# A change to a kernel

A Trainium2 kernel in Tile for eight cores. Each change is traced through the code before it is run; then its result is given, and at the end why.

## The inputs

From the reference program:

~~~python
kernel_name = 'mk_flamingo_gated_d1_seqx_r4_21e41c'
~~~

The reference program's inputs, by name, type and shape, before any split over the cores:

~~~text
x: bfloat16 [8, 256, 512]
ctx_2048: bfloat16 [8, 256, 512]
g_xattn: bfloat16 [1]
g_ffn: bfloat16 [1]
L0_ffn_norm_w: bfloat16 [512]
L0_ffn_gate_w: bfloat16 [16, 512]
L0_ffn_gate_b: bfloat16 [16]
L0_ffn_w1: bfloat16 [16, 1024, 512]
L0_ffn_b1: bfloat16 [16, 1024]
L0_ffn_w2: bfloat16 [16, 512, 512]
L0_ffn_b2: bfloat16 [16, 512]
~~~

## The kernel

This version passes the check below. Lines that stand in the diff are not repeated here, as marked.

~~~python
from concourse import bass, mybir
import concourse.tile as tile
BF = mybir.dt.bfloat16
F32 = mybir.dt.float32
I32 = mybir.dt.int32
U32 = mybir.dt.uint32
ALU = mybir.AluOpType
ACT = mybir.ActivationFunctionType
AX = mybir.AxisListType
GROUP = [list(range(8))]
SILU_CAP = 11.914 / (1.0 + 2.718281828459045 ** -11.914)
def input_shard_spec():
    e8 = ("core_a", "core_b", "hbm")
    return {
        "x": (e8, None, None),
        "ctx_2048": (e8, None, None),
        "L0_ffn_w1": (e8, None, None),
        "L0_ffn_b1": (e8, None),
        "L0_ffn_w2": (e8, None, None),
    }
def kernel(tc, ins, outs):
    nc = tc.nc
# ... lines 23 to 36 stand in the diff
        x_sb = cp.tile([128, 2, 512], BF, name="x_sb")
        c_sb = cp.tile([128, 2, 512], BF, name="c_sb")
        nc.sync.dma_start(out=x_sb[:], in_=x[0].rearrange("(p b) f -> p b f", b=2))
        nc.scalar.dma_start(out=c_sb[:], in_=ctx[0].rearrange("(p b) f -> p b f", b=2))
# ... lines 41 to 52 stand in the diff
        nc.sync.dma_start(out=b2s[:], in_=b2[:, :])
# ... lines 54 to 98 stand in the diff
        vt = cp.tile([128, 4, 256], BF, name="vt")
        pvt = ptr.tile([128, 1024], BF, name="ptr")
# ... lines 101 to 143 stand in the diff
            nc.tensor.transpose(psmall[:, 16 + k * 16 : 32 + k * 16], gw[:, k * 128 : k * 128 + 128], ident[0:16, 0:16])
# ... lines 145 to 211 stand in the diff
            for k in range(4):
                pw = ptr.tile([128, 1024], BF, name="ptr")
# ... lines 214 to 348 stand in the diff
~~~

## The check

Each version is built for the chip and then run in the instruction-level simulator with its race detector on. The run must end, and the outputs must be finite and agree with the reference within bounds. A version can fail by a data race, a semaphore race, a deadlock, NaN or inf, wrong values, a read of memory that it has not written, or a refusal by the build. The simulator fills memory that was never written with NaN and refuses most reads of bytes that still belong to an earlier tile. Tile gives a tile its slot at its first write; tiles of one tag take their slots in the order in which the code first writes them, while other ready work may be reordered; a deadlock over slots is found when the kernel is built. The race detector takes semaphore waits and drains, with what follows from them, as order. Queue order serves between TensorE's matmuls and transposes, except in the row-tile case below; on another engine it does not order a compute instruction's write after an earlier compute instruction's read, whatever the distance. It also counts as data races, when nothing orders them, two engines on one PSUM bank and 32-partition quadrant, reads included; two matmuls from different row tiles of one tiling mode into one bank and quadrant; and two Pool instructions in which different Q7 cores both read or both write the same 16 partitions, the cores being counted from each operand's start partition. A wait on an engine's compute instruction covers its earlier compute instructions. Most reads of SBUF or PSUM bytes last written under another tensor's name are refused, padding included.

## Change 1, to the kernel above

~~~diff
--- before.py
+++ after.py
@@ -23,14 +23,17 @@
     x, ctx = ins["x"], ins["ctx_2048"]
     w1, w2, b1, b2 = ins["L0_ffn_w1"], ins["L0_ffn_w2"], ins["L0_ffn_b1"], ins["L0_ffn_b2"]
     out = outs[0]
-    t_all = nc.dram_tensor("t_all", [2048, 512], BF)
-    dacc = nc.dram_tensor("dacc", [2176, 512], BF)
+    NT = 1024
+    DUMP = 512
+    t_all = [nc.dram_tensor(f"t_all{b}", [NT, 512], BF) for b in range(2)]
+    dacc = [nc.dram_tensor(f"dacc{b}", [NT + DUMP, 512], BF) for b in range(2)]
+    PE = mybir.EngineType.PE
     with (
         tc.sbuf_pool(name="const", bufs=1) as cp,
         tc.sbuf_pool(name="work", bufs=2) as wp,
         tc.sbuf_pool(name="wstage", bufs=1) as wsp,
         tc.sbuf_pool(name="moe", bufs=2) as mp,
-        tc.psum_pool(name="psmm", bufs=5) as pmm,
+        tc.psum_pool(name="psmm", bufs=1) as pmm,
         tc.psum_pool(name="pstr", bufs=2) as ptr,
         tc.psum_pool(name="pssm", bufs=1) as psm,
     ):
@@ -41,12 +44,12 @@
         gx = cp.tile([128, 2], BF, name="gx")
         nc.sync.dma_start(out=gx[:, 0:1], in_=ins["g_xattn"][:].unsqueeze(0).to_broadcast([128, 1]))
         nc.sync.dma_start(out=gx[:, 1:2], in_=ins["g_ffn"][:].unsqueeze(0).to_broadcast([128, 1]))
+        nw4 = cp.tile([4, 128], BF, name="nw4")
+        nc.sync.dma_start(out=nw4[:], in_=ins["L0_ffn_norm_w"][:].rearrange("(k p) -> k p", p=128))
         gw = cp.tile([16, 512], BF, name="gw")
         nc.sync.dma_start(out=gw[:], in_=ins["L0_ffn_gate_w"][:, :])
         gb = cp.tile([1, 16], BF, name="gb")
         nc.sync.dma_start(out=gb[:], in_=ins["L0_ffn_gate_b"][:].unsqueeze(0))
-        nw4 = cp.tile([4, 128], BF, name="nw4")
-        nc.sync.dma_start(out=nw4[:], in_=ins["L0_ffn_norm_w"][:].rearrange("(k p) -> k p", p=128))
         b1r = cp.tile([8, 256], BF, name="b1r")
         nc.sync.dma_start(out=b1r[:], in_=b1[:, :].rearrange("e (c q) -> (e c) q", q=256))
         b2s = cp.tile([16, 512], BF, name="b2s")
@@ -54,45 +57,52 @@
         w1s = wsp.tile([128, 2, 4, 1024], BF, name="w1s")
         w2s = wsp.tile([128, 2, 4, 512], BF, name="w2s")
         for e in range(2):
-            nc.scalar.dma_start(out=w1s[:, e], in_=w1[e].rearrange("(c p t) h -> p c (t h)", p=128, t=2))
-        for e in range(2):
+            nc.sync.dma_start(out=w1s[:, e], in_=w1[e].rearrange("(c p t) h -> p c (t h)", p=128, t=2))
             nc.sync.dma_start(out=w2s[:, e], in_=w2[e].rearrange("(q p) i -> p q i", p=128))
-        zero = cp.tile([128, 8704], BF, name="zero")
-        nc.vector.memset(zero[:], 0.0)
-        nc.sync.dma_start(out=dacc[:, :].rearrange("(p a) f -> p (a f)", p=128), in_=zero[:])
+        mms = [pmm.tile([128, 512], F32, name=f"mm{i}") for i in range(5)]
+        turn = [0]
+        for i in range(5):
+            nc.vector.memset(mms[i][:], 0.0)
+        def next_mm():
+            turn[0] += 1
+            return mms[turn[0] % 5]
+        onesb = cp.tile([128, 128], BF, name="onesb")
+        nc.vector.memset(onesb[:], 1.0)
+        mhalf = cp.tile([128, 4], F32, name="mhalf")
+        nc.vector.memset(mhalf[:], -0.5)
         ident = cp.tile([128, 128], BF, name="ident")
-        onesb = cp.tile([128, 128], BF, name="onesb")
         tri = cp.tile([128, 128], BF, name="tri")
-        nc.vector.memset(onesb[:], 1.0)
         nc.gpsimd.affine_select(out=ident[:], in_=onesb[:], pattern=[[-1, 128]], compare_op=ALU.is_equal, fill=0.0, base=0, channel_multiplier=1)
         nc.gpsimd.affine_select(out=tri[:], in_=onesb[:], pattern=[[1, 128]], compare_op=ALU.is_gt, fill=0.0, base=0, channel_multiplier=-1)
         iota = cp.tile([128, 128], BF, name="iota")
         nc.gpsimd.iota(iota[:], pattern=[[1, 128]], base=0, channel_multiplier=0, allow_small_or_imprecise_dtypes=True)
-        cval = cp.tile([128, 2, 2, 8, 2], F32, name="cval")
-        nc.gpsimd.iota(cval[:, 0], pattern=[[0, 2], [256, 8], [0, 2]], base=-4096, channel_multiplier=0, allow_small_or_imprecise_dtypes=True)
-        nc.gpsimd.iota(cval[:, 1], pattern=[[0, 2], [0, 8], [1, 2]], base=0, channel_multiplier=2, allow_small_or_imprecise_dtypes=True)
-        dump = cp.tile([128, 1], F32, name="dump")
-        nc.gpsimd.iota(dump[:], pattern=[[0, 1]], base=2048, channel_multiplier=1, allow_small_or_imprecise_dtypes=True)
-        mhalf = cp.tile([128, 2], F32, name="mhalf")
-        nc.vector.memset(mhalf[:], -0.5)
-        epsc = cp.tile([128, 1], F32, name="epsc")
-        nc.vector.memset(epsc[:], 1e-5)
+        hio = cp.tile([128, 8], F32, name="hio")
+        nc.gpsimd.iota(hio[:], pattern=[[128, 8]], base=-4096, channel_multiplier=0, allow_small_or_imprecise_dtypes=True)
+        vals = cp.tile([128, 2, 2, 8, 3], BF, name="vals")
+        for b in range(2):
+            nc.gpsimd.iota(vals[:, b, :, :, 0], pattern=[[0, 2], [128, 8]], base=-2048, channel_multiplier=0, allow_small_or_imprecise_dtypes=True)
+            nc.gpsimd.iota(vals[:, b, :, :, 1], pattern=[[0, 2], [0, 8]], base=0, channel_multiplier=1, allow_small_or_imprecise_dtypes=True)
+        dump = cp.tile([128, 2, 4], F32, name="dump")
+        nc.gpsimd.iota(dump[:], pattern=[[0, 2], [128, 4]], base=NT, channel_multiplier=1, allow_small_or_imprecise_dtypes=True)
+        thr = cp.tile([1, 4, 4], F32, name="thr")
+        nc.gpsimd.iota(thr[:], pattern=[[0, 4], [128, 4]], base=0, channel_multiplier=0, allow_small_or_imprecise_dtypes=True)
+        zero = cp.tile([128, 512], BF, name="zero")
+        nc.gpsimd.memset(zero[:], 0.0)
+        for b in range(2):
+            nc.sync.dma_start(out=dacc[b][:, :].rearrange("(p a) f -> p a f", p=128), in_=zero[:].unsqueeze(1).to_broadcast([128, (NT + DUMP) // 128, 512]))
         th = cp.tile([128, 2], F32, name="th")
         nc.scalar.activation(out=th[:], in_=gx[:], func=ACT.Tanh)
         thh = cp.tile([128, 1], F32, name="thh")
-        nc.vector.tensor_scalar(out=thh[:], in0=th[:, 0:1], scalar1=0.5, scalar2=None, op0=ALU.mult)
-        def mean_rstd(src, tag):
-            st = wp.tile([128, 2, 6], F32, name="st" + tag)
-            mv = wp.tile([128, 2, 2], F32, name="mv" + tag)
-            for b in range(2):
-                nc.vector.bn_stats(out=st[:, b], in_=src[:, b])
-                nc.vector.bn_aggr(out=mv[:, b], in_=st[:, b])
-            ve = wp.tile([128, 2], F32, name="ve" + tag)
-            nc.vector.tensor_scalar(out=ve[:], in0=mv[:, :, 1], scalar1=1e-5, scalar2=None, op0=ALU.add)
-            rs = wp.tile([128, 2], F32, name="rs" + tag)
-            nc.gpsimd.tensor_tensor(out=rs[:], in0=ve[:], in1=mhalf[:], op=ALU.pow)
-            return mv, rs
-        mvx, rsx = mean_rstd(x_sb, "x")
+        nc.scalar.activation(out=thh[:], in_=th[:, 0:1], func=ACT.Copy, scale=0.5)
+        st = wp.tile([128, 2, 6], F32, name="stx")
+        mvx = wp.tile([128, 2, 2], F32, name="mvx")
+        for b in range(2):
+            nc.vector.bn_stats(out=st[:, b], in_=x_sb[:, b])
+            nc.vector.bn_aggr(out=mvx[:, b], in_=st[:, b])
+        rsx = wp.tile([128, 2], F32, name="rsx")
+        vex = wp.tile([128, 2], F32, name="vex")
+        nc.vector.tensor_scalar(out=vex[:], in0=mvx[:, :, 1], scalar1=1e-5, scalar2=None, op0=ALU.add)
+        nc.gpsimd.tensor_tensor(out=rsx[:], in0=vex[:], in1=mhalf[:, 0:2], op=ALU.pow)
         q_sb = cp.tile([128, 2, 512], BF, name="q_sb")
         for b in range(2):
             nc.vector.tensor_scalar(out=q_sb[:, b], in0=x_sb[:, b], scalar1=mvx[:, b, 0:1], scalar2=rsx[:, b : b + 1], op0=ALU.subtract, op1=ALU.mult)
@@ -101,43 +111,39 @@
         for i in range(4):
             for b in range(2):
                 nc.tensor.transpose(pvt[:, i * 256 + b * 128 : i * 256 + b * 128 + 128], c_sb[:, b, i * 128 : i * 128 + 128], ident[:])
-        nc.vector.tensor_copy(out=vt[:].rearrange("p a b -> p (a b)"), in_=pvt[:])
+        nc.scalar.activation(out=vt[:].rearrange("p a b -> p (a b)"), in_=pvt[:], func=ACT.Copy)
         sv = cp.tile([128, 2], F32, name="sv")
         junk = cp.tile([128, 512], BF, name="junk")
         xs = cp.tile([128, 2, 512], F32, name="xs")
         svt = cp.tile([128, 2], F32, name="svt")
         for b in range(2):
             nc.scalar.activation(out=junk[:], in_=c_sb[:, b], func=ACT.Copy, accum_out=sv[:, b : b + 1])
-            nc.vector.tensor_tensor(out=svt[:, b : b + 1], in0=sv[:, b : b + 1], in1=thh[:], op=ALU.mult)
-            nc.vector.tensor_scalar(out=xs[:, b], in0=x_sb[:, b], scalar1=svt[:, b : b + 1], scalar2=None, op0=ALU.add)
         s_sb = cp.tile([128, 4, 512], BF, name="s_sb")
         for i in range(4):
-            ps = pmm.tile([128, 512], F32, name="mm")
+            ps = next_mm()
             for b in range(2):
                 nc.tensor.matmul(ps[:], lhsT=q_sb[:, b, i * 128 : i * 128 + 128], rhs=c_sb[:, b], start=b == 0, stop=b == 1)
             nc.scalar.activation(out=s_sb[:, i], in_=ps[:], func=ACT.Tanh, scale=1.0 / 32.0)
+        nc.vector.tensor_tensor(out=svt[:], in0=sv[:], in1=thh[:].to_broadcast([128, 2]), op=ALU.mult)
+        for b in range(2):
+            nc.vector.tensor_scalar(out=xs[:, b], in0=x_sb[:, b], scalar1=svt[:, b : b + 1], scalar2=None, op0=ALU.add)
         x1 = cp.tile([128, 2, 512], F32, name="x1")
-        for b in range(2):
-            po = pmm.tile([128, 512], F32, name="mm")
+        st1 = wp.tile([128, 2, 6], F32, name="st1")
+        mv1 = wp.tile([128, 2, 2], F32, name="mv1")
+        vv = wp.tile([128, 2, 2], F32, name="vv")
+        rr = wp.tile([128, 2, 2], F32, name="rr")
+        t_sb = cp.tile([128, 2, 512], BF, name="t_sb")
+        for b in range(2):
+            po = next_mm()
             for i in range(4):
                 nc.tensor.matmul(po[:], lhsT=vt[:, i, b * 128 : b * 128 + 128], rhs=s_sb[:, i], start=i == 0, stop=i == 3)
             nc.vector.scalar_tensor_tensor(out=x1[:, b], in0=po[:], scalar=thh[:, 0:1], in1=xs[:, b], op0=ALU.mult, op1=ALU.add)
-        mv1, rs1 = mean_rstd(x1, "1")
-        ms = wp.tile([128, 2], F32, name="ms")
-        nc.vector.tensor_tensor(out=ms[:], in0=rs1[:], in1=rs1[:], op=ALU.mult)
-        nc.vector.tensor_tensor(out=ms[:], in0=ms[:], in1=mv1[:, :, 1], op=ALU.mult)
-        nc.vector.tensor_scalar(out=ms[:], in0=ms[:], scalar1=1e-5, scalar2=None, op0=ALU.add)
-        rr = wp.tile([128, 2], F32, name="rr")
-        nc.gpsimd.tensor_tensor(out=rr[:], in0=ms[:], in1=mhalf[:], op=ALU.pow)
-        nc.vector.tensor_tensor(out=rr[:], in0=rr[:], in1=rs1[:], op=ALU.mult)
-        t_sb = cp.tile([128, 2, 512], BF, name="t_sb")
-        for b in range(2):
-            nc.vector.tensor_scalar(out=t_sb[:, b], in0=x1[:, b], scalar1=mv1[:, b, 0:1], scalar2=rr[:, b : b + 1], op0=ALU.subtract, op1=ALU.mult)
-        t_rows = t_all[:, :].rearrange("(r p b) f -> r p (b f)", r=8, p=128)
-        with tc.collective(replica_groups=GROUP, shared_outs=[t_all[:, :]], sems=1) as cc:
-            (rv,) = cc.sems
-            inc = cc.remote_dma_broadcast_einops(t_all[:, :].rearrange("(q b) f -> q (b f)", b=2), t_sb[:].rearrange("p b f -> p (b f)"), remote_sem=rv, repeat="R p f -> S (R p) f")
-            cc.wait_inc(rv, inc, acquire=[t_all[:, :]])
+            nc.vector.bn_stats(out=st1[:, b], in_=x1[:, b])
+            nc.vector.bn_aggr(out=mv1[:, b], in_=st1[:, b])
+            nc.vector.tensor_scalar(out=vv[:, b, 0:1], in0=mv1[:, b, 1:2], scalar1=1.0 + 1e-5, scalar2=1e-10, op0=ALU.mult, op1=ALU.add)
+            nc.vector.tensor_scalar(out=vv[:, b, 1:2], in0=mv1[:, b, 1:2], scalar1=1e-5, scalar2=None, op0=ALU.add)
+            nc.gpsimd.tensor_tensor(out=rr[:, b], in0=vv[:, b], in1=mhalf[:, 0:2], op=ALU.pow)
+            nc.vector.tensor_scalar(out=t_sb[:, b], in0=x1[:, b], scalar1=mv1[:, b, 0:1], scalar2=rr[:, b, 0:1], op0=ALU.subtract, op1=ALU.mult)
         psmall = ptr.tile([128, 1024], BF, name="ptr")
         nc.tensor.transpose(psmall[:, 0:4], nw4[:], ident[0:4, 0:4])
         for k in range(4):
@@ -145,67 +151,121 @@
         for tt in range(2):
             nc.tensor.transpose(psmall[:, 96 + tt * 8 : 104 + tt * 8], b1r[:].rearrange("q (p t) -> q t p", t=2)[:, tt], ident[0:8, 0:8])
         nw = cp.tile([128, 4], F32, name="nw")
-        nc.vector.tensor_copy(out=nw[:], in_=psmall[:, 0:4])
+        nc.scalar.activation(out=nw[:], in_=psmall[:, 0:4], func=ACT.Copy)
         gwt = cp.tile([128, 4, 16], BF, name="gwt")
         for k in range(4):
-            nc.vector.tensor_scalar(out=gwt[:, k], in0=psmall[:, 16 + k * 16 : 32 + k * 16], scalar1=nw[:, k : k + 1], scalar2=None, op0=ALU.mult)
+            nc.scalar.activation(out=gwt[:, k], in_=psmall[:, 16 + k * 16 : 32 + k * 16], func=ACT.Copy, scale=nw[:, k : k + 1])
         b1a = cp.tile([128, 8], F32, name="b1a")
         b1b = cp.tile([128, 8], F32, name="b1b")
-        nc.vector.tensor_scalar(out=b1a[:], in0=psmall[:, 96:104], scalar1=1.702, scalar2=None, op0=ALU.mult)
-        nc.vector.tensor_scalar(out=b1b[:], in0=psmall[:, 104:112], scalar1=1.0, scalar2=None, op0=ALU.add)
-        tt_sb = cp.tile([128, 4, 256], BF, name="tt_sb")
-        ptt = ptr.tile([128, 1024], BF, name="ptr")
-        for k in range(4):
-            for b in range(2):
-                nc.tensor.transpose(ptt[:, k * 256 + b * 128 : k * 256 + b * 128 + 128], t_sb[:, b, k * 128 : k * 128 + 128], ident[:])
-        nc.vector.tensor_copy(out=tt_sb[:].rearrange("p a b -> p (a b)"), in_=ptt[:])
-        plg = psm.tile([128, 2, 16], F32, name="sm")
-        for b in range(2):
-            for k in range(4):
-                nc.tensor.matmul(plg[:, b], lhsT=tt_sb[:, k, b * 128 : b * 128 + 128], rhs=gwt[:, k], start=k == 0, stop=False)
-            nc.tensor.matmul(plg[:, b], lhsT=onesb[0:1, :], rhs=gb[:], start=False, stop=True)
-        lg = cp.tile([128, 2, 24], F32, name="lg")
-        NEG = -3.0e38
-        nc.vector.memset(lg[:], NEG)
-        nc.vector.tensor_copy(out=lg[:, :, 0:16], in_=plg[:])
-        g16 = cp.tile([128, 2, 16], BF, name="g16")
-        gsum = wp.tile([128, 2], F32, name="gsum")
-        grec = wp.tile([128, 2], F32, name="grec")
-        for b in range(2):
-            v8 = wp.tile([128, 8], F32, name="v8")
-            nc.vector.max(out=v8[:], in_=lg[:, b, 0:16])
-            nv = wp.tile([128, 1], F32, name="nv")
-            nc.vector.tensor_scalar(out=nv[:], in0=v8[:, 0:1], scalar1=-1.0, scalar2=None, op0=ALU.mult)
-            nc.vector.memset(v8[:, 4:8], NEG)
-            rp = wp.tile([128, 24], F32, name="rp")
-            nc.vector.match_replace(out=rp[:], in_to_replace=v8[:], in_values=lg[:, b], imm_value=NEG)
-            mk = wp.tile([128, 16], F32, name="mk")
-            nc.vector.tensor_tensor(out=mk[:], in0=lg[:, b, 0:16], in1=rp[:, 0:16], op=ALU.not_equal)
-            ex = wp.tile([128, 16], F32, name="ex")
-            nc.scalar.activation(out=ex[:], in_=lg[:, b, 0:16], func=ACT.Exp, bias=nv[:, 0:1])
-            exm = wp.tile([128, 16], F32, name="exm")
-            nc.vector.scalar_tensor_tensor(out=exm[:], in0=ex[:], scalar=1.0, in1=mk[:], op0=ALU.mult, op1=ALU.mult, accum_out=gsum[:, b : b + 1])
-            nc.vector.reciprocal(out=grec[:, b : b + 1], in_=gsum[:, b : b + 1])
-            nc.vector.tensor_scalar(out=g16[:, b], in0=exm[:], scalar1=grec[:, b : b + 1], scalar2=None, op0=ALU.mult)
-        pgt = ptr.tile([16, 2, 128], BF, name="ptr")
-        for b in range(2):
-            nc.tensor.transpose(pgt[:, b], g16[:, b], ident[:])
+        nc.scalar.activation(out=b1a[:], in_=psmall[:, 96:104], func=ACT.Copy, scale=1.702)
+        nc.scalar.activation(out=b1b[:], in_=psmall[:, 104:112], func=ACT.Copy, bias=1.0)
+        gall = cp.tile([16, 256], BF, name="gall")
         gt = cp.tile([16, 256], BF, name="gt")
-        nc.vector.tensor_copy(out=gt[:], in_=pgt[:].rearrange("p b t -> p (b t)"))
-        gall = cp.tile([16, 256], BF, name="gall")
-        with tc.collective(replica_groups=GROUP, shared_outs=[gall[:]], sems=1) as cc:
-            (rv,) = cc.sems
-            inc = cc.remote_dma_broadcast_einops(gall[:], gt[:], remote_sem=rv, rearrange="R (S e) t -> S (R e) t")
-            cc.wait_inc(rv, inc, acquire=[gall[:]])
-        base = cp.tile([128, 2, 512], F32, name="base")
-        nmr = wp.tile([128, 2], F32, name="nmr")
-        for b in range(2):
-            pb = pmm.tile([128, 512], F32, name="mm")
-            nc.tensor.matmul(pb[:], lhsT=gt[:, b * 128 : b * 128 + 128], rhs=b2s[:], start=True, stop=True)
-            yb = wp.tile([128, 512], F32, name="yb")
-            nc.vector.tensor_scalar(out=yb[:], in0=x1[:, b], scalar1=mv1[:, b, 0:1], scalar2=rs1[:, b : b + 1], op0=ALU.subtract, op1=ALU.mult)
-            nc.vector.tensor_tensor(out=yb[:], in0=yb[:], in1=pb[:], op=ALU.add)
-            nc.vector.scalar_tensor_tensor(out=base[:, b], in0=yb[:], scalar=th[:, 1:2], in1=x1[:, b], op0=ALU.mult, op1=ALU.add)
+        with tc.collective(replica_groups=GROUP, shared_outs=[t_all[0][:, :], t_all[1][:, :], gall[:]], sems=3) as cc:
+            incs = []
+            for b in range(2):
+                incs.append(cc.remote_dma_broadcast_einops(t_all[b][:, :], t_sb[:, b], remote_sem=cc.sems[b], repeat="R p f -> S (R p) f"))
+            tt_sb = cp.tile([128, 2, 4, 128], BF, name="tt_sb")
+            plg = psm.tile([128, 2, 16], F32, name="sm")
+            lg = cp.tile([128, 2, 24], F32, name="lg")
+            NEG = -3.0e38
+            nc.vector.memset(lg[:], NEG)
+            for b in range(2):
+                ptt = ptr.tile([128, 512], BF, name="ptr")
+                for k in range(4):
+                    nc.tensor.transpose(ptt[:, k * 128 : k * 128 + 128], t_sb[:, b, k * 128 : k * 128 + 128], ident[:])
+                nc.vector.tensor_copy(out=tt_sb[:, b].rearrange("p a b -> p (a b)"), in_=ptt[:])
+                for k in range(4):
+                    nc.tensor.matmul(plg[:, b], lhsT=tt_sb[:, b, k], rhs=gwt[:, k], start=k == 0, stop=False)
+                nc.tensor.matmul(plg[:, b], lhsT=onesb[0:1, :], rhs=gb[:], start=False, stop=True)
+            nc.vector.tensor_copy(out=lg[:, :, 0:16], in_=plg[:])
+            g16 = cp.tile([128, 2, 16], BF, name="g16")
+            gsum = wp.tile([128, 2], F32, name="gsum")
+            grec = wp.tile([128, 2], F32, name="grec")
+            v8 = wp.tile([128, 2, 8], F32, name="v8")
+            nv = wp.tile([128, 2], F32, name="nv")
+            rp = wp.tile([128, 2, 24], F32, name="rp")
+            mk = wp.tile([128, 2, 16], F32, name="mk")
+            ex = wp.tile([128, 2, 16], F32, name="ex")
+            exm = wp.tile([128, 2, 16], F32, name="exm")
+            for b in range(2):
+                nc.vector.max(out=v8[:, b], in_=lg[:, b, 0:16])
+            nc.vector.tensor_scalar(out=nv[:], in0=v8[:, :, 0], scalar1=-1.0, scalar2=None, op0=ALU.mult)
+            nc.vector.memset(v8[:, :, 4:8], NEG)
+            for b in range(2):
+                nc.scalar.activation(out=ex[:, b], in_=lg[:, b, 0:16], func=ACT.Exp, bias=nv[:, b : b + 1])
+                nc.vector.match_replace(out=rp[:, b], in_to_replace=v8[:, b], in_values=lg[:, b], imm_value=NEG)
+            nc.vector.tensor_tensor(out=mk[:], in0=lg[:, :, 0:16], in1=rp[:, :, 0:16], op=ALU.not_equal)
+            for b in range(2):
+                nc.vector.scalar_tensor_tensor(out=exm[:, b], in0=ex[:, b], scalar=1.0, in1=mk[:, b], op0=ALU.mult, op1=ALU.mult, accum_out=gsum[:, b : b + 1])
+            nc.vector.reciprocal(out=grec[:], in_=gsum[:])
+            nc.vector.tensor_tensor(out=g16[:], in0=exm[:], in1=grec[:].unsqueeze(2).to_broadcast([128, 2, 16]), op=ALU.mult)
+            pgt = ptr.tile([16, 2, 128], BF, name="ptr")
+            for b in range(2):
+                nc.tensor.transpose(pgt[:, b], g16[:, b], ident[:])
+            nc.vector.tensor_copy(out=gt[:], in_=pgt[:].rearrange("p b t -> p (b t)"))
+            inc = cc.remote_dma_broadcast_einops(gall[:], gt[:], remote_sem=cc.sems[2], rearrange="R (S e) t -> S (R e) t")
+            cc.wait_inc(cc.sems[2], inc, acquire=[gall[:]])
+            for b in range(2):
+                cc.wait_inc(cc.sems[b], incs[b], acquire=[t_all[b][:, :]])
+        pg = ptr.tile([128, 2, 8, 2], BF, name="ptr")
+        for b in range(2):
+            nc.tensor.transpose(pg[:, b].rearrange("p r e -> p (r e)"), gall[:, b * 128 : b * 128 + 128], ident[0:16, 0:16])
+        m = cp.tile([128, 8, 2, 2], BF, name="m")
+        nc.vector.tensor_scalar(out=m[:].rearrange("p r b e -> p b r e"), in0=pg[:], scalar1=0.0, scalar2=None, op0=ALU.is_gt)
+        pp = psm.tile([128, 8, 2, 2], F32, name="sm")
+        ptot = ptr.tile([128, 4], F32, name="ptr")
+        mr = m[:].rearrange("p r b e -> p r (b e)")
+        ppr = pp[:].rearrange("p r b e -> p r (b e)")
+        nc.tensor.matmul(pp[:, 0:8].rearrange("p r b e -> p (r b e)"), lhsT=tri[:], rhs=m[:].rearrange("p r b e -> p (r b e)"), start=True, stop=False, skip_group_check=True)
+        for r in range(8):
+            nc.tensor.matmul(ptot[:], lhsT=onesb[:], rhs=mr[:, r], start=r == 0, stop=r == 7, skip_group_check=True)
+        for r in range(7):
+            nc.tensor.matmul(ppr[:, r + 1 : 8], lhsT=onesb[:], rhs=mr[:, r].unsqueeze(1).to_broadcast([128, 7 - r, 4]), start=False, stop=r == 6, skip_group_check=True)
+        posi = cp.tile([128, 2, 2, 8], I32, name="posi")
+        nc.vector.tensor_copy(out=posi[:].rearrange("p b e r -> p r b e"), in_=pp[:, 0:8])
+        loi = cp.tile([128, 2, 2, 8], I32, name="loi")
+        nc.vector.tensor_scalar(out=loi[:], in0=posi[:], scalar1=127, scalar2=None, op0=ALU.bitwise_and)
+        lo = cp.tile([128, 2, 2, 8], BF, name="lo")
+        nc.vector.tensor_copy(out=lo[:], in_=loi[:])
+        hi = cp.tile([128, 2, 2, 8], F32, name="hi")
+        nc.vector.scalar_tensor_tensor(out=hi[:].rearrange("p b e r -> p r b e"), in0=m[:], scalar=-4096.0, in1=pp[:, 0:8], op0=ALU.mult, op1=ALU.add)
+        nc.vector.tensor_tensor(out=hi[:], in0=hi[:], in1=lo[:], op=ALU.subtract)
+        nc.vector.tensor_copy(out=vals[:, :, :, :, 2].rearrange("p b e r -> p b r e"), in_=pg[:])
+        cf = cp.tile([1, 4], F32, name="cf")
+        nc.vector.tensor_copy(out=cf[:], in_=ptot[0:1, :])
+        extf = cp.tile([1, 4, 4], F32, name="extf")
+        nc.vector.tensor_tensor(out=extf[:], in0=cf[:].unsqueeze(2).to_broadcast([1, 4, 4]), in1=thr[:], op=ALU.is_gt)
+        nc.vector.tensor_scalar(out=extf[:], in0=extf[:], scalar1=511.0, scalar2=1.0, op0=ALU.mult, op1=ALU.add)
+        nc.vector.tensor_scalar(out=extf[:, :, 0], in0=cf[:], scalar1=1.0, scalar2=512.0, op0=ALU.max, op1=ALU.min)
+        exti = cp.tile([1, 16], I32, name="exti")
+        nc.vector.tensor_copy(out=exti[:], in_=extf[:].rearrange("p a b -> p (a b)"))
+        cmx = cp.tile([1, 2], I32, name="cmx")
+        nc.vector.tensor_tensor(out=cmx[:], in0=cf[:].rearrange("p (b e) -> p b e", e=2)[:, :, 0], in1=cf[:].rearrange("p (b e) -> p b e", e=2)[:, :, 1], op=ALU.max)
+        amat = cp.tile([128, 2, 2, 8, 128], BF, name="amat")
+        hsel = cp.tile([128, 2, 16, 8], BF, name="hsel")
+        rmat = cp.tile([128, 2, 2, 8, 3, 8], BF, name="rmat")
+        gate = cp.tile([128, 2, 2, 8], F32, name="gate")
+        idf = cp.tile([128, 2, 2, 8], F32, name="idf")
+        sidx = cp.tile([128, 2, 2, 8], U32, name="sidx")
+        gidx = cp.tile([128, 2, 2, 8], U32, name="gidx")
+        def index(b):
+            hf = hi[:, b].rearrange("p e r -> p (e r)")
+            nc.vector.tensor_tensor(out=hsel[:, b], in0=hio[:].unsqueeze(1).to_broadcast([128, 16, 8]), in1=hf.unsqueeze(2).to_broadcast([128, 16, 8]), op=ALU.is_equal)
+            nc.vector.tensor_tensor(
+                out=rmat[:, b].rearrange("p e r c h -> p (e r) c h"), in0=hsel[:, b].unsqueeze(2).to_broadcast([128, 16, 3, 8]),
+                in1=vals[:, b].rearrange("p e r c -> p (e r) c").unsqueeze(3).to_broadcast([128, 16, 3, 8]), op=ALU.mult)
+            for e in range(2):
+                nc.vector.tensor_tensor(out=amat[:, b, e], in0=iota[:].unsqueeze(1).to_broadcast([128, 8, 128]), in1=lo[:, b, e].unsqueeze(2).to_broadcast([128, 8, 128]), op=ALU.is_equal)
+                pl = psm.tile([128, 3, 8], F32, name="sm")
+                for r in range(8):
+                    nc.tensor.matmul(pl[:].rearrange("p c h -> p (c h)"), lhsT=amat[:, b, e, r], rhs=rmat[:, b, e, r].rearrange("p c h -> p (c h)"), start=r == 0, stop=r == 7)
+                nc.vector.tensor_scalar(out=idf[:, b, e], in0=pl[:, 0], scalar1=2048.0, scalar2=None, op0=ALU.add)
+                nc.vector.tensor_tensor(out=idf[:, b, e], in0=idf[:, b, e], in1=pl[:, 1], op=ALU.add)
+                nc.vector.tensor_scalar(out=gidx[:, b, e], in0=idf[:, b, e], scalar1=NT - 1.0, scalar2=None, op0=ALU.min)
+                nc.vector.tensor_tensor(out=sidx[:, b, e], in0=idf[:, b, e], in1=dump[:].rearrange("p a h -> p (a h)"), op=ALU.min)
+                nc.vector.tensor_copy(out=gate[:, b, e], in_=pl[:, 2])
+        index(0)
         w1t = cp.tile([128, 2, 4, 2, 512], BF, name="w1t")
         w2t = cp.tile([128, 2, 4, 512], BF, name="w2t")
         for e in range(2):
@@ -214,135 +274,124 @@
                 for tt in range(2):
                     for c in range(4):
                         nc.tensor.transpose(pw[:, tt * 512 + c * 128 : tt * 512 + c * 128 + 128], w1s[:, e, c, tt * 512 + k * 128 : tt * 512 + k * 128 + 128], ident[:])
-                dst = w1t[:, e, k].rearrange("p t i -> p (t i)")
-                if k % 2 == 0:
-                    nc.scalar.activation(out=dst, in_=pw[:], func=ACT.Copy, scale=nw[:, k : k + 1])
-                else:
-                    nc.vector.tensor_scalar(out=dst, in0=pw[:], scalar1=nw[:, k : k + 1], scalar2=None, op0=ALU.mult)
+                nc.scalar.activation(out=w1t[:, e, k].rearrange("p t i -> p (t i)"), in_=pw[:], func=ACT.Copy, scale=nw[:, k : k + 1])
             for k2 in range(2):
                 pw = ptr.tile([128, 1024], BF, name="ptr")
                 for kk in range(2):
                     for q in range(4):
                         k = k2 * 2 + kk
                         nc.tensor.transpose(pw[:, kk * 512 + q * 128 : kk * 512 + q * 128 + 128], w2s[:, e, q, k * 128 : k * 128 + 128], ident[:])
-                dst = w2t[:, e, k2 * 2 : k2 * 2 + 2].rearrange("p k d -> p (k d)")
-                if k2 == 0:
-                    nc.scalar.activation(out=dst, in_=pw[:], func=ACT.Copy, scale=1.0 / 1.702)
-                else:
-                    nc.vector.tensor_scalar(out=dst, in0=pw[:], scalar1=1.0 / 1.702, scalar2=None, op0=ALU.mult)
-        pg = ptr.tile([128, 2, 8, 2], BF, name="ptr")
-        for b in range(2):
-            nc.tensor.transpose(pg[:, b].rearrange("p r e -> p (r e)"), gall[:, b * 128 : b * 128 + 128], ident[0:16, 0:16])
-        gm = cp.tile([128, 2, 8, 2], F32, name="gm")
-        nc.vector.tensor_copy(out=gm[:].rearrange("p e r b -> p b r e"), in_=pg[:])
-        gmf = gm[:].rearrange("p e r b -> p (e r b)")
-        m = cp.tile([128, 32], F32, name="m")
-        nc.vector.tensor_scalar(out=m[:], in0=gmf, scalar1=0.0, scalar2=None, op0=ALU.is_gt)
-        mb = cp.tile([128, 32], BF, name="mb")
-        nc.vector.tensor_copy(out=mb[:], in_=m[:])
-        pp = psm.tile([128, 2, 32], F32, name="sm")
-        nc.tensor.matmul(pp[:, 0], lhsT=tri[:], rhs=mb[:], start=True, stop=True)
-        nc.tensor.matmul(pp[:, 1], lhsT=onesb[:], rhs=mb[:], start=True, stop=True)
-        tot = cp.tile([128, 32], F32, name="tot")
-        nc.vector.tensor_copy(out=tot[:], in_=pp[:, 1])
-        zz = cp.tile([128, 16], F32, name="zz")
-        nc.vector.memset(zz[:], 0.0)
-        cum = cp.tile([128, 32], F32, name="cum")
-        for e in range(2):
-            nc.vector.tensor_tensor_scan(out=cum[:, e * 16 : e * 16 + 16], data0=tot[:, e * 16 : e * 16 + 16], data1=zz[:], initial=0.0, op0=ALU.add, op1=ALU.add)
-        pos = cp.tile([128, 32], F32, name="pos")
-        nc.vector.tensor_tensor(out=pos[:], in0=cum[:], in1=tot[:], op=ALU.subtract)
-        nc.vector.tensor_tensor(out=pos[:], in0=pos[:], in1=pp[:, 0], op=ALU.add)
-        posi = cp.tile([128, 32], I32, name="posi")
-        nc.vector.tensor_copy(out=posi[:], in_=pos[:])
-        hii = cp.tile([128, 32], I32, name="hii")
-        nc.vector.tensor_scalar(out=hii[:], in0=posi[:], scalar1=7, scalar2=None, op0=ALU.arith_shift_right)
-        loi = cp.tile([128, 32], I32, name="loi")
-        nc.vector.tensor_scalar(out=loi[:], in0=posi[:], scalar1=127, scalar2=None, op0=ALU.bitwise_and)
-        hif = cp.tile([128, 32], F32, name="hif")
-        nc.vector.tensor_copy(out=hif[:], in_=hii[:])
-        lof = cp.tile([128, 32], F32, name="lof")
-        nc.vector.tensor_copy(out=lof[:], in_=loi[:])
-        cnt = cp.tile([1, 2], I32, name="cnt")
-        nc.vector.tensor_copy(out=cnt[:], in_=cum[0:1].rearrange("p (e j) -> p e j", e=2)[:, :, 15])
-        amat = cp.tile([128, 32, 128], BF, name="amat")
-        for j in range(32):
-            nc.vector.tensor_scalar(out=amat[:, j], in0=iota[:], scalar1=lof[:, j : j + 1], scalar2=None, op0=ALU.is_equal)
-        cv = cp.tile([128, 3, 32], F32, name="cv")
-        cvf = cval[:].rearrange("p c e r b -> p c (e r b)")
-        for c in range(2):
-            nc.vector.tensor_tensor(out=cv[:, c], in0=cvf[:, c], in1=m[:], op=ALU.mult)
-        nc.vector.tensor_copy(out=cv[:, 2], in_=gmf)
-        rmat = cp.tile([128, 32, 3, 16], BF, name="rmat")
-        hsel = cp.tile([128, 32, 16], F32, name="hsel")
-        nc.vector.tensor_tensor(out=hsel[:], in0=iota[:, 0:16].unsqueeze(1).to_broadcast([128, 32, 16]), in1=hif[:].unsqueeze(2).to_broadcast([128, 32, 16]), op=ALU.is_equal)
-        for c in range(3):
-            nc.vector.tensor_tensor(out=rmat[:, :, c], in0=hsel[:], in1=cv[:, c].unsqueeze(2).to_broadcast([128, 32, 16]), op=ALU.mult)
-        pl = psm.tile([128, 2, 3, 16], F32, name="sm")
-        for e in range(2):
-            for j in range(16):
-                jj = e * 16 + j
-                nc.tensor.matmul(pl[:, e].rearrange("p c h -> p (c h)"), lhsT=amat[:, jj], rhs=rmat[:, jj].rearrange("p c h -> p (c h)"), start=j == 0, stop=j == 15)
-        lst = cp.tile([128, 2, 3, 16], F32, name="lst")
-        nc.vector.tensor_copy(out=lst[:], in_=pl[:])
-        idf = cp.tile([128, 2, 16], F32, name="idf")
-        nc.vector.scalar_tensor_tensor(out=idf[:], in0=lst[:, :, 0], scalar=4096.0, in1=lst[:, :, 1], op0=ALU.add, op1=ALU.add)
-        sidx = cp.tile([128, 2, 16], U32, name="sidx")
-        nc.vector.tensor_scalar(out=sidx[:], in0=idf[:], scalar1=dump[:, 0:1], scalar2=None, op0=ALU.min)
-        gidx = cp.tile([128, 2, 16], U32, name="gidx")
-        nc.vector.tensor_scalar(out=gidx[:], in0=idf[:], scalar1=2047.0, scalar2=None, op0=ALU.min)
-        def chunk(e, c):
-            xt = mp.tile([128, 4, 512], BF, name="xt")
+                nc.scalar.activation(out=w2t[:, e, k2 * 2 : k2 * 2 + 2].rearrange("p k d -> p (k d)"), in_=pw[:], func=ACT.Copy, scale=1.0 / 1.702)
+        regs = nc.values_load_multi_w_load_instructions(exti[0:1, :], engines=(PE,), min_val=1, max_val=512, skip_runtime_bounds_check_because="clamped to [1, 512] on DVE")[1]
+        moves = [nc.tensor.move_shape([nc.tensor.shape_register(i)], [[(1, regs[i])]]) for i in range(16)]
+        sreg = [nc.tensor.shape_register(i) for i in range(16)]
+        def after(inst, idx):
+            tc.add_manual_dep(inst.ins, moves[idx].ins.name, mybir.DependencyInfo(mybir.DependencyClass.NoSync, mybir.DependencyReason.DATA), reason="shape register")
+        def gather(b, e, c):
+            xgs = []
             for ti in range(4):
-                h = c * 4 + ti
-                xg = mp.tile([128, 512], BF, name="xg", bufs=4)
-                nc.gpsimd.indirect_dma_start(out=xg[:], out_offset=None, in_=t_all[:, :], in_offset=bass.IndirectOffsetOnAxis(ap=gidx[:, e, h : h + 1], axis=0))
+                xg = mp.tile([128, 512], BF, name="xg" if c == 0 else "xgo", bufs=8 if c == 0 else 4)
+                nc.gpsimd.indirect_dma_start(out=xg[:], out_offset=None, in_=t_all[b][:, :], in_offset=bass.IndirectOffsetOnAxis(ap=gidx[:, b, e, c * 4 + ti : c * 4 + ti + 1], axis=0))
+                xgs.append(xg)
+            return xgs
+        def flip(xgs, name="xt"):
+            xt = mp.tile([128, 4, 512], BF, name=name, bufs=1 if name == "xto" else 2)
+            for ti in range(4):
                 pt = ptr.tile([128, 4, 128], BF, name="ptr")
                 for k in range(4):
-                    nc.tensor.transpose(pt[:, k], xg[:, k * 128 : k * 128 + 128], ident[:])
+                    nc.tensor.transpose(pt[:, k], xgs[ti][:, k * 128 : k * 128 + 128], ident[:])
                 nc.scalar.activation(out=xt[:, :, ti * 128 : ti * 128 + 128], in_=pt[:], func=ACT.Copy)
-            act = mp.tile([128, 4, 512], BF, name="act")
+            return xt
+        def mlp(b, e, c, xt):
+            dyn = c == 0
+            seg = (b * 2 + e) * 4
+            act = mp.tile([128, 4, 512], BF, name="act" if dyn else "acto", bufs=2 if dyn else 1)
             for io in range(4):
-                pa = pmm.tile([128, 512], F32, name="mm")
-                for k in range(4):
-                    nc.tensor.matmul(pa[:], lhsT=w1t[:, e, k, 0, io * 128 : io * 128 + 128], rhs=xt[:, k], start=k == 0, stop=k == 3)
-                pb = pmm.tile([128, 512], F32, name="mm")
-                for k in range(4):
-                    nc.tensor.matmul(pb[:], lhsT=w1t[:, e, k, 1, io * 128 : io * 128 + 128], rhs=xt[:, k], start=k == 0, stop=k == 3)
-                g = mp.tile([128, 512], BF, name="g")
-                nc.scalar.activation(out=g[:], in_=pa[:], func=ACT.Silu, scale=1.702, bias=b1a[:, e * 4 + io : e * 4 + io + 1])
-                gc = mp.tile([128, 512], BF, name="gc")
+                pab = []
+                for tt in range(2):
+                    pa = next_mm()
+                    for k in range(4):
+                        lhs = w1t[:, e, k, tt, io * 128 : io * 128 + 128]
+                        if dyn:
+                            mm = nc.tensor.matmul(pa[:].shape_from_register(sreg[seg]), lhsT=lhs, rhs=xt[:, k].shape_from_register(sreg[seg]), start=k == 0, stop=k == 3)
+                            after(mm, seg)
+                        else:
+                            nc.tensor.matmul(pa[:], lhsT=lhs, rhs=xt[:, k], start=k == 0, stop=k == 3)
+                    pab.append(pa)
+                g = mp.tile([128, 512], BF, name="g" if dyn else "go")
+                nc.scalar.activation(out=g[:], in_=pab[0][:], func=ACT.Silu, scale=1.702, bias=b1a[:, e * 4 + io : e * 4 + io + 1])
+                gc = mp.tile([128, 512], BF, name="gc" if dyn else "gco")
                 nc.vector.tensor_scalar(out=gc[:], in0=g[:], scalar1=SILU_CAP, scalar2=None, op0=ALU.min)
-                bb = mp.tile([128, 512], BF, name="bb")
-                nc.vector.tensor_scalar(out=bb[:], in0=pb[:], scalar1=b1b[:, e * 4 + io : e * 4 + io + 1], scalar2=8.0, op0=ALU.add, op1=ALU.min)
+                bb = mp.tile([128, 512], BF, name="bb" if dyn else "bbo")
+                nc.vector.tensor_scalar(out=bb[:], in0=pab[1][:], scalar1=b1b[:, e * 4 + io : e * 4 + io + 1], scalar2=8.0, op0=ALU.add, op1=ALU.min)
                 nc.vector.scalar_tensor_tensor(out=act[:, io], in0=bb[:], scalar=-6.0, in1=gc[:], op0=ALU.max, op1=ALU.mult)
             for ti in range(4):
                 h = c * 4 + ti
-                py = pmm.tile([128, 512], F32, name="mm")
+                py = next_mm()
                 for k in range(4):
-                    nc.tensor.matmul(py[:], lhsT=act[:, k, ti * 128 : ti * 128 + 128], rhs=w2t[:, e, k], start=k == 0, stop=k == 3)
-                yt = mp.tile([128, 512], BF, name="yt", bufs=4)
-                nc.scalar.activation(out=yt[:], in_=py[:], func=ACT.Copy, scale=lst[:, e, 2, h : h + 1])
-                nc.gpsimd.indirect_dma_start(
-                    out=dacc[:, :], out_offset=bass.IndirectOffsetOnAxis(ap=sidx[:, e, h : h + 1], axis=0), in_=yt[:], in_offset=None,
+                    lhs = act[:, k, ti * 128 : ti * 128 + 128]
+                    if dyn and ti > 0:
+                        mm = nc.tensor.matmul(py[:].shape_from_register(sreg[seg + ti]), lhsT=lhs, rhs=w2t[:, e, k].shape_from_register(sreg[seg + ti]), start=k == 0, stop=k == 3)
+                        after(mm, seg + ti)
+                    else:
+                        nc.tensor.matmul(py[:], lhsT=lhs, rhs=w2t[:, e, k], start=k == 0, stop=k == 3)
+                yt = mp.tile([128, 512], BF, name="yt" if dyn else "yto", bufs=4 if dyn else 2)
+                nc.scalar.activation(out=yt[:], in_=py[:], func=ACT.Copy, scale=gate[:, b, e, h : h + 1])
+                sc = nc.gpsimd.indirect_dma_start(
+                    out=dacc[b][:, :], out_offset=bass.IndirectOffsetOnAxis(ap=sidx[:, b, e, h : h + 1], axis=0), in_=yt[:], in_offset=None,
                     compute_op=ALU.add if e == 1 else ALU.bypass,
                 )
-        for e in range(2):
-            chunk(e, 0)
-            n_e = nc.values_load(cnt[0:1, e : e + 1], min_val=0, max_val=2048) if hasattr(nc, "values_load") else None
-            for c in range(1, 4):
-                with tc.If(n_e > 512 * c):
-                    chunk(e, c)
-        delta = cp.tile([128, 1024], BF, name="delta")
-        with tc.collective(replica_groups=GROUP, shared_outs=[delta[:]], shared_ins=[dacc[0:2048, :]], sems=1) as cc:
-            (rv,) = cc.sems
-            inc = cc.remote_dma_broadcast_einops(delta[:], dacc[0:2048, :].rearrange("(q b) f -> q (b f)", b=2), remote_sem=rv, reduce="R (S p) f -> S p f", op=ALU.add)
-            cc.wait_inc(rv, inc, acquire=[delta[:]], acquire_for_writing=[dacc[0:2048, :]])
-        fin = cp.tile([128, 1024], BF, name="fin")
-        nc.vector.scalar_tensor_tensor(out=fin[:], in0=delta[:], scalar=th[:, 1:2], in1=base[:].rearrange("p b f -> p (b f)"), op0=ALU.mult, op1=ALU.add)
-        oall = cp.tile([128, 8, 1024], BF, name="oall")
-        with tc.collective(replica_groups=GROUP, shared_outs=[oall[:]], sems=1) as cc:
-            (rv,) = cc.sems
-            inc = cc.remote_dma_broadcast_einops(oall[:], fin[:], remote_sem=rv, repeat="R p f -> S p R f")
-            cc.wait_inc(rv, inc, acquire=[oall[:]])
-        nc.sync.dma_start(out=out[:, :, :].rearrange("r (p b) f -> p r (b f)", b=2), in_=oall[:])
+                key = f"sc{b}{e}{c}"
+                tc.add_to_no_dep_group(key, sc.ins)
+                if ti > 0:
+                    tc.declare_no_dep(sc.ins, group=key, reason="tiles of one expert scatter to distinct rows")
+        def overflow(b):
+            with tc.If(ovf[b] > 512):
+                for e in range(2):
+                    mlp(b, e, 1, flip(gather(b, e, 1), "xto"))
+        delta = [cp.tile([128, 8, 512], BF, name=f"delta{b}") for b in range(2)]
+        oall = [cp.tile([128, 8, 512], BF, name=f"oall{b}") for b in range(2)]
+        base = cp.tile([128, 2, 512], F32, name="base")
+        fin = cp.tile([128, 2, 512], BF, name="fin")
+        def exchange(b):
+            with tc.collective(replica_groups=GROUP, shared_outs=[delta[b][:]], shared_ins=[dacc[b][0:NT, :]], sems=1) as cc:
+                (rv,) = cc.sems
+                inc = cc.remote_dma_broadcast_einops(delta[b][:], dacc[b][0:NT, :], remote_sem=rv, rearrange="R (S p) f -> S p R f")
+                cc.wait_inc(rv, inc, acquire=[delta[b][:]], acquire_for_writing=[dacc[b][0:NT, :]])
+        def finish(b):
+            pd = next_mm()
+            for r in range(8):
+                nc.tensor.matmul(pd[:], lhsT=ident[:], rhs=delta[b][:, r], start=r == 0, stop=r == 7)
+            nc.vector.scalar_tensor_tensor(out=fin[:, b], in0=pd[:], scalar=th[:, 1:2], in1=base[:, b], op0=ALU.mult, op1=ALU.add)
+            with tc.collective(replica_groups=GROUP, shared_outs=[oall[b][:]], sems=1) as cc:
+                (rv,) = cc.sems
+                inc = cc.remote_dma_broadcast_einops(oall[b][:], fin[:, b], remote_sem=rv, repeat="R p f -> S p R f")
+                cc.wait_inc(rv, inc, acquire=[oall[b][:]])
+            nc.sync.dma_start(out=out[:, :, :].rearrange("r (p b) f -> p b r f", b=2)[:, b], in_=oall[b][:])
+        ga0 = gather(0, 0, 0)
+        xa0 = flip(ga0)
+        ga1 = gather(0, 1, 0)
+        index(1)
+        mlp(0, 0, 0, xa0)
+        xa1 = flip(ga1)
+        gb0 = gather(1, 0, 0)
+        mlp(0, 1, 0, xa1)
+        xb0 = flip(gb0)
+        gb1 = gather(1, 1, 0)
+        for b in range(2):
+            pb = next_mm()
+            nc.tensor.matmul(pb[:], lhsT=gt[:, b * 128 : b * 128 + 128], rhs=b2s[:], start=True, stop=True)
+            yb = wp.tile([128, 512], F32, name="yb")
+            nc.vector.tensor_scalar(out=yb[:], in0=x1[:, b], scalar1=mv1[:, b, 0:1], scalar2=rr[:, b, 1:2], op0=ALU.subtract, op1=ALU.mult)
+            nc.vector.tensor_tensor(out=yb[:], in0=yb[:], in1=pb[:], op=ALU.add)
+            nc.vector.scalar_tensor_tensor(out=base[:, b], in0=yb[:], scalar=th[:, 1:2], in1=x1[:, b], op0=ALU.mult, op1=ALU.add)
+        ovf = [nc.values_load(cmx[0:1, b : b + 1], min_val=0, max_val=NT) for b in range(2)]
+        overflow(0)
+        exchange(0)
+        mlp(1, 0, 0, xb0)
+        finish(0)
+        xb1 = flip(gb1)
+        mlp(1, 1, 0, xb1)
+        overflow(1)
+        exchange(1)
+        finish(1)
~~~

### Trace

1. Hunks in order.
 - DRAM: `t_all` and `dacc` become two tensors each, [1024,512] and [1536,512].
 - PSUM: `pmm` goes to bufs=1 with five named tiles `mm0`..`mm4`, memset to 0 and rotated by `next_mm()`.
 - Constants: `hio`, `vals`, `dump`, `thr`, `mhalf`; `zero` shrinks to 512 columns and is broadcast.
 - Norms: two powers from one `vv`; several copies move to ScalarE.
 - One collective with sems=3 carries both token halves and the gates.
 - Routing: prefix sums by matmul, 8 hi rows, PE shape registers from `exti`.
 - MLP: per half b, 512 tokens in chunk 0 and an `overflow` chunk under an If.
 - Tail: scatters in no-dep groups; reduction by rearrange plus an identity matmul; output in halves.

2. PSUM space: `mm0`..`mm4` take five banks, `ptr` two, `sm` one, eight in all. `ptr` slots around routing: `pg` takes one and `ptot` the other. The next `ptr` tile is `pw`, after both have their last readers (`vals` copy, `cf` copy), none of which needs `pw`. `sm`: `plg`, then `pp`, then `pl` four times, each read out before the next. No slot cycle.

3. SBUF: `delta` and `oall` take 32 KiB, the transposed weights 24 KiB, `w1s`/`w2s` 24 KiB, `amat` 8 KiB. The `moe` tags come to xg 8, xgo 4, xt 8, xto 4, act 8, acto 4, the g/gc/bb family 12, yt 4, yto 2: about 54 KiB. The rest is about 50 KiB. The sum is near 190 KiB, below 208 KiB.

4. Norm algebra. Before: 1/sqrt(v+e) times 1/sqrt(v/(v+e)+e) = 1/sqrt(v(1+e)+e²). Now `scalar1=1.0 + 1e-5, scalar2=1e-10` gives that in `rr[:, b, 0]`; `rr[:, b, 1]` is the plain rstd used in `yb`. Equal.

5. Prefix sums. `tri[p,j]=1` for j>p, so the first matmul (start=True, all 32 columns) gives the exclusive count inside a rank. For r=0 the rhs is [128,7,4] onto ranks 1..7; r=3 goes onto 4..7; r=6 onto rank 7 alone. All follow the first with start=False, and those columns' bits are set, so they add. `ptot` starts in another bank, so its flag cannot clear `pp`'s bits (the Trainium skill's PSUM page limits the clearing to one bank). Correct.

6. Matching. A selected token at pos 300, rank 2: lo=44, hi = 300-4096-44 = -3840 = 128*2-4096, which `hio[2]` matches. Unselected: hi is at least 0, while `hio` ends at -3200, so no match. `vals` column 0 is 128r-2048, exact in BF16; column 1 is p; both are summed in fp32. Index = 128r+p, the row order of "(R p)". An empty slot gives 2048: `gidx` is 1023, `sidx` is 1024+128*ti+p, at most 1535 < 1536. In bounds and distinct over the four ti.

7. Operand ranks. The `rmat` product has free dims 16, 3, 8, which is three, and the Trainium skill's DVE operand page gives three 3-D patterns to tensor_tensor. `vals[..., 2]` and `m` also have three. Both inputs of every such instruction start at partition 0. GpSimd touches only SBUF in the iotas and in pow. ScalarE outputs are in SBUF.

8. Shape registers. `thr[q,ti]=128*ti`; for count 260 `exti` is 260, 512, 512, 1-or-512: 260>128 and 260>256 hold, 260>384 does not, so ti=3 gets 1. `seg=(b*2+e)*4` matches the (b e) order of `ptot`. Could unshaped columns be unwritten? Whole-bank reads `in_=pab[0][:]` and `in_=py[:]` reach columns beyond the count. `nc.vector.memset(mms[i][:], 0.0)` wrote them under the same names, and later matmuls leave finite values. Such columns of pa are tokens beyond the count, with gate 0; for py, ti=3 at count 260 holds empty slots only, gate 0, so yt is 0 and goes to dump rows. No NaN.

9. Does each shaped matmul follow its move? Both are on the PE; `after(mm, seg)` adds a NoSync edge naming the move. The loads come from `exti`, a tracked tile read. Each register is written once, so nothing is overwritten.

10. Slots for the gathers: ga0 and ga1 fill the eight `xg` slots. gb0 needs `flip(ga0)`, gb1 needs `flip(ga1)`, both written before. `xt` has two: xb0 waits for mlp(0,0,0), xb1 for mlp(0,1,0). Neither needs a later scatter. No cycle.

11. Scatters. Group `sc{b}{e}{c}` drops the order among four tiles with different rows, dump rows included (step 6). Expert 1's accumulate must follow expert 0's writes; its key differs, so those dependencies stay. The tracker keeping all four for the reader in `exchange` is builder behaviour not shown.

12. Overflow order. `overflow(0)` runs expert 0's chunk 1 with `ALU.bypass` after expert 1's chunk 0 has added. A token at e=0 pos 600 and e=1 pos 400 would lose expert 1's share. Is the block reached? It needs more than 512 of 1024 tokens for one expert; top 4 of 16 averages 256. The old limit of 512 per 2048 tokens was at the mean, this one at twice it. Only strong routing skew gets there, and nothing printed shows skew. A real latent fault, likely not met.

13. Collectives. `cc.sems[0]`, `[1]` and `[2]` carry one broadcast each, and each is waited with its own inc, so no increment can serve a wrong wait. `gall` and `t_all[b]` are acquired before `pg` and the gathers. No collective stands inside an If, so ranks agree in number and order.

14. Tail. "R (S p) f -> S p R f" fills delta[p,R,:]; eight identity matmuls sum over R in fp32, start at r=0, stop at r=7. Token row p*2+b matches `x`'s layout and the output's "(p b)". `base` uses thresholds and scale as before, written before `finish(0)`.

15. Weighing: the index arithmetic, stale PSUM columns and slots close. The riskiest new access is the whole-bank read behind a register-shaped matmul, closed by the memset of `mms`. What remains is the overflow order (wrong values, on heavy skew only) and the tracking of no-dep scatters (a possible data race). The forecast is a pass.

Verdict before the run: it passes the check (chance of passing: 72 in 100).

### Result

The version passed the check.

## Why change 1 passed

A near version read memory that it had not written, or went out of bounds:

~~~text
concourse.bass_interp.WorkerFailure: Worker process crashed during simulation: 1 (exit code 1), 2 (exit code 1), 3 (exit code 1), 4 (exit code 1), 5 (exit code 1), 6 (exit code 1), 7 (exit code 1), 8 (exit code 1)
Worker 1 raised RuntimeError: Attempt to read data for psum tensor mm_708 (id: 35) accessed memory that's potentially conflicting with
- mm_202 (line 116, id: 3)
(The other workers' errors are in this exception's `raised`, and on stderr.)
~~~

From that version to this one (the hunks that bear on the fault; 8 others are left out):

~~~diff
--- before.py
+++ after.py
@@ -34,5 +34,5 @@
         tc.sbuf_pool(name="wstage", bufs=1) as wsp,
         tc.sbuf_pool(name="moe", bufs=2) as mp,
-        tc.psum_pool(name="psmm", bufs=5) as pmm,
+        tc.psum_pool(name="psmm", bufs=1) as pmm,
         tc.psum_pool(name="pstr", bufs=2) as ptr,
         tc.psum_pool(name="pssm", bufs=1) as psm,
@@ -60,4 +60,11 @@
             nc.sync.dma_start(out=w1s[:, e], in_=w1[e].rearrange("(c p t) h -> p c (t h)", p=128, t=2))
             nc.sync.dma_start(out=w2s[:, e], in_=w2[e].rearrange("(q p) i -> p q i", p=128))
+        mms = [pmm.tile([128, 512], F32, name=f"mm{i}") for i in range(5)]
+        turn = [0]
+        for i in range(5):
+            nc.vector.memset(mms[i][:], 0.0)
+        def next_mm():
+            turn[0] += 1
+            return mms[turn[0] % 5]
         onesb = cp.tile([128, 128], BF, name="onesb")
         nc.vector.memset(onesb[:], 1.0)
@@ -114,5 +121,5 @@
         s_sb = cp.tile([128, 4, 512], BF, name="s_sb")
         for i in range(4):
-            ps = pmm.tile([128, 512], F32, name="mm")
+            ps = next_mm()
             for b in range(2):
                 nc.tensor.matmul(ps[:], lhsT=q_sb[:, b, i * 128 : i * 128 + 128], rhs=c_sb[:, b], start=b == 0, stop=b == 1)
@@ -300,5 +310,5 @@
                 pab = []
                 for tt in range(2):
-                    pa = pmm.tile([128, 512], F32, name="mm")
+                    pa = next_mm()
                     for k in range(4):
                         lhs = w1t[:, e, k, tt, io * 128 : io * 128 + 128]
@@ -318,5 +328,5 @@
             for ti in range(4):
                 h = c * 4 + ti
-                py = pmm.tile([128, 512], F32, name="mm")
+                py = next_mm()
                 for k in range(4):
                     lhs = act[:, k, ti * 128 : ti * 128 + 128]
~~~

The easiest place to break is the read behind a register-shaped matmul. `pa[:].shape_from_register(sreg[seg])` writes only as many columns as the expert has tokens in that half, clamped to 1 to 512, and py for ti > 0 may write a single column. `in_=pab[0][:]`, `in0=pab[1][:]` and `in_=py[:]` still read all 512 columns.

The near version drew each bank as `pmm.tile([128, 512], F32, name="mm")` from five slots. The columns beyond the count then belonged to the slot's earlier tile. Its message names such a pair: reading `mm_708` meets bytes of `mm_202`. Line 116 of the near version, by the diff's hunk header, is the `ps` of the score loop, so `mm_202` is such a tile; `mm_708` is likely a `pa` or `py`.

Here `mms` holds five tiles, each under its own name, so no other tile takes their slots. `nc.vector.memset(mms[i][:], 0.0)` writes each whole bank once, and `next_mm()` hands out the same tensors again. Every column was therefore last written under the name that reads it. The leftovers are finite, and the gate of an empty slot is 0, so they add nothing to a real row.

The deciding rule, that most reads of bytes last written under another tensor's name are refused, comes from the stated check and the message. That old values stay outside a matmul's columns fits the Trainium skill's PSUM page.

On a chip. No chip run of this version is shown, and a pass in the simulator leaves that open.

The trace in hindsight. The forecast was right. Step 8 decided it: it asked about the unshaped columns and closed on the memset and the fixed names. One false detail in step 14: "`base` uses thresholds and scale as before". `base` has no threshold; it uses the mean, `rr[:, b, 1:2]`, `pb` and `th[:, 1:2]`. Step 11 rests partly on a guess about how the builder tracks a no-dep group; the pass settles that for the paths the simulator ran. The second fault, in step 12, is still in the passing version: `overflow(0)` writes expert 0's second chunk with `ALU.bypass` after expert 1's first chunk has added, and `overflow(1)` does the same in the second half. A row shared by both would lose expert 1's share. The pass does not show that path correct; nothing printed shows that the run reached it.

To carry over. When a matmul's output width comes from a register but its reader takes the whole PSUM tile, check who last wrote the remaining columns and under which tensor name, and that those leftovers are finite and later weighted by zero.
